# A change to a kernel

A Trainium2 kernel in raw Bass. Each change is traced through the code before it is run; then its result is given, and at the end why.

## The inputs

From the reference program:

~~~python
kernel_name = 'mk_decoder_postln_d2_seqx_r4_0cd960'
~~~

The reference program's inputs, by name, type and shape:

~~~text
x: float32 [8, 256, 512]
ctx_2048: float32 [8, 256, 512]
mask_Bx1x2048_fk1: float32 [8, 1, 512]
L0_attn_q_out: float32 [512, 512]
L0_attn_k_out: float32 [512, 512]
L0_attn_v_out: float32 [512, 512]
L0_attn_w_out: float32 [512, 512]
L0_xattn_Wq: float32 [256, 256]
L0_xattn_bq: float32 [256]
L0_xattn_Wk: float32 [256, 256]
L0_xattn_bk: float32 [256]
L0_xattn_Wv: float32 [256, 256]
L0_xattn_bv: float32 [256]
L0_ffn_W_router: float32 [512, 8]
L0_ffn_W_gate: float32 [512, 1376]
L0_ffn_W_up: float32 [512, 1376]
L0_ffn_W_down: float32 [1376, 512]
L0_ffn_sA_gate: float32 [512, 8]
L0_ffn_sB_gate: float32 [8, 1376]
L0_ffn_sA_up: float32 [512, 8]
L0_ffn_sB_up: float32 [8, 1376]
L0_ffn_sA_down: float32 [1376, 8]
L0_ffn_sB_down: float32 [8, 512]
L0_ffn_A_gate: float32 [8, 512, 8]
L0_ffn_B_gate: float32 [8, 8, 1376]
L0_ffn_A_up: float32 [8, 512, 8]
L0_ffn_B_up: float32 [8, 8, 1376]
L0_ffn_A_down: float32 [8, 1376, 8]
L0_ffn_B_down: float32 [8, 8, 512]
L0_ffn_expert_bias: float32 [8]
L1_attn_W_dq: float32 [512, 128]
L1_attn_W_uq: float32 [128, 512]
L1_attn_q_ln_g: float32 [128]
L1_attn_q_ln_b: float32 [128]
L1_attn_W_dkv: float32 [512, 128]
L1_attn_W_ukv: float32 [128, 1024]
L1_attn_kv_ln_g: float32 [128]
L1_attn_kv_ln_b: float32 [128]
L1_attn_W_o: float32 [512, 512]
L1_xattn_Wq: float32 [512, 2048]
L1_xattn_Wk: float32 [512, 512]
L1_xattn_Wv: float32 [512, 512]
L1_xattn_Wo: float32 [2048, 512]
L1_xattn_q_norm_w: float32 [128]
L1_xattn_k_norm_w: float32 [128]
L1_ffn_router_w: float32 [512, 8]
L1_ffn_gate_w: float32 [8, 512, 512]
L1_ffn_up_w: float32 [8, 512, 512]
L1_ffn_down_w: float32 [8, 512, 512]
L1_ffn_shared_gate_w: float32 [512, 512]
L1_ffn_shared_up_w: float32 [512, 512]
L1_ffn_shared_down_w: float32 [512, 512]
~~~

## The kernel

This version passes the check below. Parts that the changes do not touch are left out, as marked.

~~~python
from contextlib import ExitStack
import concourse.bass as bass
from concourse import mybir
F32 = mybir.dt.float32
BF16 = mybir.dt.bfloat16
F32R = mybir.dt.float32r
ALU = mybir.AluOpType
ACT = mybir.ActivationFunctionType
AX = mybir.AxisListType
P = 128
B = 8
T = 256
# ... lines 13 to 22 left out
        self.base, self.per, self.at, self.first = base, [0] * 8, {}, first
        for use, bank in turn:
            self.at[use] = (bank, self.per[bank])
            self.per[bank] += 1
        self.after = [n + turns * per for n, per in zip(base, self.per)]
# ... lines 28 to 37 left out
        self.after, self.now = self.last.after, self.loop
# ... lines 39 to 55 left out
def high_part_act(act, out, x):
    return act.copy(out.bitcast(F32R), x)
def subtract(engine, out, x, part):
    return engine.tensor_tensor(out.bitcast(F32R), x, part, ALU.subtract)
def split_matmul(pe, out, stationary, moving, start, stop, **more):
    pairs = [(0, 0), (0, 1), (1, 0)]
    for k, (a, b) in enumerate(pairs):
# ... lines 63 to 193 left out
def self_attention(core, name, x_src, x_dst, weights, latent):
# ... lines 195 to 216 left out
    with ExitStack() as ctx:
# ... lines 218 to 291 left out
        def _(pool):
            if latent:
# ... lines 294 to 297 left out
                for j, key in enumerate(("q_g", "kv_g")):
                    pool.dma_start(gamma[:, j:j + 1], weights[key].rearrange("(p a) -> p a", a=1)).then_inc(weights_loaded, 16)
                for j, key in enumerate(("q_b", "kv_b")):
# ... lines 301 to 316 left out
        def _(act):
            for key, w in {**whole_w, "o": w_o}.items():
                act.dma_start(w[:, :, :], weights[key].rearrange("(c p) n -> p c n", p=P)).then_inc(loaded[key], 16)
            def take_xT(turn, u, own):
                for j in range(2):
                    use = f"xT{j}.{u}"
                    wait_full(act, use, turn)
                    act.copy(xT[:, 2 * j:2 * j + 2, :], psum[uses.bank(use)][:, :].rearrange("p (c t) -> p c t", c=2))\
# ... lines 325 to 338 left out
            def sequence(turn, u, following):
# ... lines 340 to 345 left out
                for j in range(TT):
                    use = f"v{j}.{u}"
                    wait_full(act, use, turn)
                    act.copy(v[:, j, :], psum[uses.bank(use)][:, :]).then_inc(free[uses.bank(use)], 1)
# ... lines 350 to 361 left out
                def spread_out(c):
# ... lines 363 to 366 left out
                    act.copy(spread[:, c % 2, :], psum[uses.bank(use)][:, 0:T]).then_inc(free[uses.bank(use)], 1)
# ... lines 368 to 566 left out
                        ins = pe.matmul(bank[:, :], core.ident_bf[:, :], core.causal[:, :, :], start=False, stop=True)
                    else:
                        h = 4 * c + 2 * (k - 1)
                        pe.matmul(bank[:, :], qT[:, c, P:T], k_of_head[:, h:h + 2, :], start=True, stop=False)
                        ins = pe.matmul(bank[:, :].rearrange("p (h s) -> p h s", h=2)[:, :, P:T], core.ident_bf[:, :],
                                        core.causal[:, 0:2, :], start=False, stop=True)
                    done(ins, use)
                def transposes(n):
                    use, c, k = f"T{n}.{u}", n // 3, n % 3
                    wait_bank(pe, use, turn)
                    wait_free(pe, f"S{n}.{u}", turn)
                    for j in range(4):
                        ins = pe.transpose(psum[uses.bank(use)][:, j * P:(j + 1) * P],
                                           probs[:, n % 3, j * P:(j + 1) * P], core.ident[:, :])
                    done(ins, use)
                def context(c):
                    use = f"R{c}.{u}"
                    wait_bank(pe, use, turn)
                    pe.wait_ge(inverse_spread, b * 4 + (c + 1))
                    for t in range(TT):
                        ins = pe.transpose(psum[uses.bank(use)][:, t * P:(t + 1) * P],
                                           inverse_rows[:, c % 2, 4 * t:4 * t + 4, :].rearrange("p h d -> p (h d)"),
                                           core.ident[:, :])
                    done(ins, use)
                    use = f"O{c}.{u}"
                    wait_bank(pe, use, turn)
                    for k in (1, 2):
                        wait_free(pe, f"T{3 * c + k}.{u}", turn)
                    for i in range(4):
                        pe.matmul(psum[uses.bank(use)][DH * i:DH * i + DH, 0:T], v[:, 0, (4 * c + i) * DH:(4 * c + i + 1) * DH],
                                  probsT[:, c % 2, i, 0:T], start=True, stop=False)
                    for i in range(4):
                        ins = pe.matmul(psum[uses.bank(use)][DH * i:DH * i + DH, P:T], v[:, 1, (4 * c + i) * DH:(4 * c + i + 1) * DH],
                                        probsT[:, c % 2, i, T:3 * P], start=False, stop=True)
                    done(ins, use)
                for n in range(UNITS + LAG + 1):
                    if n < UNITS:
                        scores(n)
                    if LAG <= n < UNITS + LAG:
                        transposes(n - LAG)
                    m = n - LAG - 1
                    if m >= 0 and m % 3 == 2:
                        context(m // 3)
                    if n == FRONT_AT and following:
                        transpose_x(*following)
                if latent and following:
                    low_product(*following)
                for t in range(TT):
                    use = f"y{t}.{u}"
                    wait_bank(pe, use, turn)
                    if latent:
                        pe.wait_ge(loaded["o"], 16)
                        if t == 0:
                            wait_free(pe, f"O3.{u}", turn)
                    else:
                        wait_split("o")
                    for c in range(4):
                        if latent:
                            ins = pe.matmul(psum[uses.bank(use)][:, :], ctxT[:, c, t * P:(t + 1) * P], w_o[:, c, :],
                                            start=c == 0, stop=c == 3)
                            continue
                        if t == 0 and c >= 2:
                            pe.wait_ge(ctx_steps, b * 8 + (2 * c + 2))
                        ins = split_matmul(pe, psum[uses.bank(use)][:, :], [part[:, c, t * P:(t + 1) * P] for part in (ctx_high, ctx_rest)],
                                           (high_w["o"][:, c, :], rest_w["o"][:, c, :]), start=c == 0, stop=c == 3)
                    done(ins, use)
                if latent and following:
                    transpose_low(*following)
            uses.walk(pe, front, sequence)
SIZE = T
CH = SIZE // H
POS = D
PT = POS // P
PARTS = 3
PAIRS = [(0, 0), (0, 1), (1, 0), (0, 2), (1, 1), (2, 0)]
MASK_ROW = CH * len(PAIRS)
MAX_ROW = MASK_ROW + len(PAIRS)
ROWS = MAX_ROW + PARTS
SCALE = float(CH) ** -0.5
NEG = 1e6
# ... lines 647 to 656 stand in the diff
STACKED_MASK = 48
STACKED_MAX = 51
STACKED_ROWS = 53
def xattn_schedule(has_prev, own, has_next, has_second):
    steps = []
    def add(step):
        there = {"''": has_prev, "'": has_next, "+": has_second}
        for end in ("''", "'", "+"):
            if step[0].endswith(end):
                if there[end]:
                    steps.append(step)
                return
        if own:
            steps.append(step)
    for q in range(SLOTS + 4):
        if q < SLOTS:
            n = (q + UNIT_LEAD) // 2
            if q % 2 == 0:
                add(("exp", q))
# ... lines 676 to 690 stand in the diff
                add((kind + "'", (q - at) // 16 - 2))
        for step, at in ((("stats''", 0), 10), (("inverse''", 1), 18), (("stats''", 1), 49),
                         (("normalise''", 0), 57), (("inverse", 0), 50)):
            if q == at:
                add(step)
        for n in range(UNITS_IN_TAIL):
            if q == SLOTS + n:
                add(("score'", UNIT_LEAD // 2 + n))
        if q >= 5 and (q - 5) % 4 == 0:
            add(("context", (q - 5) // 4))
    return steps
def cross_attention_masked(core, name, x_src, ctx_src, x_dst, mask, mask_cols, weights):
    nc = core.nc
    def listed(tag, steps, ring):
        out = []
        for kind, n in steps:
            if kind in ("score", "score'"):
                out.append((f"{tag}{kind}{n}", (0, 2)[ring[0] % 2]))
                ring[0] += 1
            elif kind == "exp":
                out.append((f"{tag}exp{n}", (4, 5, 7)[n % 3]))
            elif kind in ("shift", "shift'", "project+", "values'"):
                out.append((f"{tag}{kind}{n}", (0, 2)[ring[0] % 2]))
                ring[0] += 1
            elif kind == "context" and n % 4 == 0:
                out.append((f"{tag}context{n // 4}", 6))
        return out
    first, lead, start, middle, without, last, end = (xattn_schedule(*there) for there in (
        (False, False, False, True), (False, False, True, True), (False, True, True, True), (True, True, True, True),
        (True, True, True, False), (True, True, False, False), (True, False, False, False)))
    ring = [0]
    before = BankUses(core.uses, listed("a", first, ring) + listed("b", lead, ring), 1)
    opening = BankUses(before.after, listed("0", start, ring) + listed("1", middle, ring), 1)
    looped = BankUses(opening.after, listed("0", middle, ring) + listed("1", middle, ring), TURNS - 2)
    ending = BankUses(looped.after, listed("0", without, ring) + listed("1", last, ring), 1)
    core.uses = ending.after
    full, free, psum = core.bank_full, core.bank_free, core.psum
    with ExitStack() as ctx:
        core.ctx_stage = ctx
        def sb(tag, shape, dtype=F32):
            return ctx.enter_context(nc.sbuf_tensor(f"{name}_{tag}", shape, dtype))
        def sem(tag):
            return core.semaphore(f"{name}_{tag}")
        def lasting_sem(tag):
            return core.ctx.enter_context(nc.semaphore(f"{name}_{tag}"))
        x = sb("x", [P, 2, TT, POS])
        z = sb("z", [P, 2, TT, POS])
        stats = sb("stats", [P, TT, 6])
        moments = sb("moments", [P, TT, 2])
        vareps = sb("vareps", [P, TT])
        rstd = sb("rstd", [P, TT])
        context = sb("context", [P, 2, TT, POS])
        target_mask = sb("target_mask", [P, 2, POS])
        out_mask = sb("out_mask", [P, 2, POS])
        source_mask = sb("source_mask", [P, B, PT])
        mask_rows = sb("mask_rows", [B, POS])
        mask_whole = sb("mask_whole", [B, 2, POS])
        mask_parts = sb("mask_parts", [B, 2, 2, POS])
        w_q = sb("w_q", [P, TT, SIZE])
        w_k = sb("w_k", [P, TT, SIZE])
        w_v = sb("w_v", [P, TT, SIZE])
        b_q = sb("b_q", [P, TT])
        b_k = sb("b_k", [P, TT])
        b_v = sb("b_v", [P, 2, SIZE])
        whole = sb("whole", [P, 2, TT, POS])
        parts = sb("parts", [P, 2, 2, TT, POS])
        stacked = [[sb(f"stacked_{w}{u}", [P, H // 2, POS]) for u in range(2)] for w in "qk"]
        v_biased = sb("v_biased", [P, 2, 2, SIZE])
        v = sb("v", [P, 2, PT, H, 2 * CH])
        minus_max = sb("minus_max", [P, 2, 4, PT])
        max_parts = sb("max_parts", [P, PT, 2, 2, 2])
        max_rows = sb("max_rows", [8, 2, POS])
        probs = sb("probs", [P, 8, POS])
        heads_out = sb("heads_out", [P, 2, POS])
        heads = sb("heads", [P, 2, POS])
        sums = sb("sums", [FOLD, 2, P])
        inverse = sb("inverse", [FOLD, 2, P])
        inverse_rows = sb("inverse_rows", [P, 2, POS])
        parts_dram = nc.dram_tensor(f"{name}_parts_dram", (2, 2, 2, SIZE, POS), F32).ap()
        mask_dram = nc.dram_tensor(f"{name}_mask_parts_dram", (2, B, len(STACKED_PAIRS), POS), F32).ap()
# ... lines 771 to 836 left out
        def _(sp):
# ... lines 838 to 852 left out
            def stack(b, u, part):
                for w in (1, 0):
                    for half in range(2):
                        for j, pair in enumerate(STACKED_PAIRS):
# ... lines 857 to 878 left out
            for w in range(2):
                for j, pair in enumerate(STACKED_PAIRS):
# ... lines 881 to 922 left out
                pool.memset(v[:, u, :, :, CH:2 * CH], 0.0).then_inc(cleared, 1)
                pool.wait_ge(cleared, 5 + 2 * u)
                pool.memset(v[:, u, :, :, CH:CH + 1], 1.0).then_inc(cleared, 1)
            def take_low(b, n):
                w, m = n // 2, n % 2
                pool.wait_ge(high_ready, b * 4 + (n + 1))
                subtract(pool, parts[:, w, 1, m, :], whole[:, w, m, :], parts[:, w, 0, m, :]).then_inc(low_ready, 1)
            def combine(b, u, n, loads):
                s = (b * 2 + n) * (COMBINE_STEPS // 2)
                pool.wait_ge(heads_read[n], b * 16 + 16)
                pool.wait_ge(inverse_loaded[n], b * 16 + 16)
                pool.tensor_tensor(heads[:, n, :], heads[:, n, :], inverse_rows[:, n, :], ALU.mult).then_inc(combine_steps, 1)
                pool.wait_ge(combine_steps, s + 1)
                pool.wait_ge(z_loaded[u], loads * 32)
                pool.tensor_tensor(heads[:, n, :], heads[:, n, :], out_mask[:, u, :], ALU.mult).then_inc(combine_steps, 1)
                pool.wait_ge(combine_steps, s + 2)
                pool.tensor_tensor(z[:, u, n, :], heads[:, n, :], z[:, u, n, :], ALU.add).then_inc(combine_steps, 1)
            def send_shift(b, u, n):
                pool.wait_ge(shift_copied, b * 4 + (n + 1))
                pool.sem_inc(pool_waited, 1)
                for half in range(2):
                    row = HALF * half + STACKED_MAX
                    pool.dma_start(stacked[0][u][row:row + 2, 2 * n:2 * n + 2, :],
                                   max_rows[4 * half:4 * half + 4, n % 2, :]).then_inc(shift_ready[n % 2], 16)
            def send_inverse(b, u, n):
                pool.wait_ge(inverted, b * 2 + (n + 1))
                pool.sem_inc(pool_waited, 1)
                pool.dma_start(inverse_dram[u, n].rearrange("h (k f) -> (h k) f", f=P), inverse[:, n, :]).then_inc(inverse_written[n], 16)
            def spread_inverse(b, u, n):
                pool.wait_ge(inverse_written[n], b * 16 + 16)
                pool.sem_inc(pool_waited, 1)
                pool.dma_start(inverse_rows[:, n, :], inverse_dram[u, n].unsqueeze(1).broadcast_to([H // 2, CH, POS]))\
                    .then_inc(inverse_loaded[n], 16)
            def run(steps, at, b, u):
                prev, own, second = ("stats''", 1) in steps, ("exp", 0) in steps, ("project+", 0) in steps
                following = ("values'", 0) in steps
                if own:
                    send_shift(b, u, 2)
                if prev:
                    send_inverse(b - 1, 1 - u, 1)
                    spread_inverse(b - 1, 1 - u, 1)
                    combine(b - 1, 1 - u, 1, at.loads(-1))
                if own:
                    send_shift(b, u, 3)
                if second:
                    for n in range(3):
                        take_low(b + 2, n)
                if following:
                    send_shift(b + 1, 1 - u, 0)
                if prev:
                    pool.wait_ge(moved, b * NORM_STEPS)
                    pool.tensor_tensor(rstd[:, :], vareps[:, :], core.minus_half[:, 0:TT], ALU.pow).then_inc(rstd_ready, 1)
                if own:
                    send_inverse(b, u, 0)
                if second:
                    take_low(b + 2, 3)
                if own:
                    spread_inverse(b, u, 0)
                if following:
                    send_shift(b + 1, 1 - u, 1)
                if own:
                    combine(b, u, 0, at.loads(0))
            every_sequence(pool, run)
        @block.scalar
        def _(act):
            act.dma_start(b_q[:, :], weights["bq"]).then_inc(constants_loaded, 16)
            act.dma_start(b_k[:, :], weights["bk"]).then_inc(constants_loaded, 16)
            act.dma_start(b_v[:, :, :], weights["bv"].rearrange("(a b n) -> a b n", a=1, b=1).broadcast_to([P, 2, SIZE]))\
                .then_inc(constants_loaded, 16)
            act.dma_start(source_mask[:, :, :], mask_cols).then_inc(constants_loaded, 16)
            act.wait_ge(constants_loaded, CONSTANTS)
            def run(steps, at, b, u):
                for kind, n in steps:
                    if kind == "exp":
                        if n >= 8:
                            c, s = divmod((n - 8) // 4, PT)
                            if s == PT - 1:
                                at.wait_full(act, f"context{c}")
                            else:
                                act.wait_ge(context_done, b * (4 * (PT - 1)) + (c * (PT - 1) + s + 1))
# ... lines 1003 to 1011 stand in the diff
                        act.sem_inc(shift_copied, 1)
                    if kind == "round+":
                        w, m = n // 2, n % 2
                        act.wait_ge(whole_ready, (b + 2) * 4 + (n + 1))
                        high_part_act(act, parts[:, w, 0, m, :], whole[:, w, m, :]).then_inc(high_ready, 1)
                    if kind == "mask'":
                        at.wait_free(act, f"values'{n}")
                        if isinstance(b, int) and b == -1:
                            act.wait_ge(cleared, 8)
                        for s in (2 * n, 2 * n + 1):
                            ins = act.activation(v[:, 1 - u, s, :, 0:CH], v_biased[:, n, s % 2, :].rearrange("p (h d) -> p h d", h=H),
                                                 ACT.Copy, scale=source_mask[:, b + 1, s:s + 1])
                        ins.then_inc(v_ready, 1)
                    if kind == "context" and n % 4 == 3:
                        c = n // 4
                        at.wait_full(act, f"context{c}")
                        if not (isinstance(b, int) and b == 0 and c < 2):
                            act.wait_ge(heads_written[c % 2], b * 32 + c // 2 * 16)
                        act.copy(heads_out[:, c % 2, :], psum[6]).then_inc(free[6], 1)
                        at.wait_free(act, f"context{c}")
                        act.sem_inc(heads_copied, 1)
            every_sequence(act, run)
        @block.vector
        def _(dve):
            dve.wait_ge(masks_loaded, 16)
            dve.tensor_scalar(mask_whole[:, 0, :], mask_rows[:, :], NEG / SCALE, None, ALU.mult).then_inc(mask_split, 1)
            dve.tensor_scalar(mask_whole[:, 1, :], mask_rows[:, :], 1.0, None, ALU.subtract).then_inc(mask_split, 1)
            dve.wait_ge(mask_split, 2)
            high_part(dve, mask_parts[:, :, 0, :], mask_whole[:, :, :]).then_inc(mask_split, 1)
            dve.wait_ge(mask_split, 3)
            subtract(dve, mask_parts[:, :, 1, :], mask_whole[:, :, :], mask_parts[:, :, 0, :]).then_inc(mask_split, 1)
            dve.wait_ge(constants_loaded, CONSTANTS)
            def run(steps, at, b, u):
                nb = b + 1
                for kind, n in steps:
                    if kind in ("score", "score'"):
                        use, h, t, c = f"{kind}{n}", n // 4 * 2, n % 4, n // 8
                        at.wait_full(dve, use)
                        dve.tensor_reduce(minus_max[:, c % 2, h % 4:h % 4 + 2, t], at.pair(use), AX.X, ALU.max, negate=True)\
                            .then_inc(free[at.bank(use)], 1)
                    if kind in ("maxima", "maxima'"):
                        owner = b if kind == "maxima" else nb
                        s = (owner * 4 + n) * 2
                        by_tile = minus_max[:, n % 2].rearrange("p (i g) t -> p t g i", g=2)
                        at.wait_free(dve, f"score{8 * n + 7}" if kind == "maxima" else f"score'{8 * n + 7}")
                        high_part(dve, max_parts[:, :, :, 0, :], by_tile).then_inc(max_steps, 1)
                        dve.wait_ge(max_steps, s + 1)
                        subtract(dve, max_parts[:, :, :, 1, :], by_tile, max_parts[:, :, :, 0, :]).then_inc(max_steps, 1)
                    if kind == "whole+":
                        w, m = n // 2, n % 2
                        at.wait_full(dve, f"project+{n}")
                        if n == 0 and not (isinstance(b, int) and b == -2):
                            dve.wait_ge(parts_written, (b + 2) * 32)
                        bank = at.bank(f"project+{n}")
                        dve.scalar_tensor_tensor(out=whole[:, w, m, :], in0=psum[bank], scalar=(b_q, b_k)[w][:, m:m + 1],
                                                 in1=target_mask[:, u, :], op0=ALU.add, op1=ALU.mult).then_inc(free[bank], 1)
                        at.wait_free(dve, f"project+{n}")
                        dve.sem_inc(whole_ready, 1)
                    if kind == "bias'":
                        at.wait_full(dve, f"values'{n}")
                        bank = at.bank(f"values'{n}")
                        dve.tensor_tensor(v_biased[:, n], psum[bank].rearrange("p (s n) -> p s n", s=2), b_v[:, :, :], ALU.add).then_inc(free[bank], 1)
                    if kind in ("inverse", "inverse''"):
                        owner = b if kind == "inverse" else b - 1
                        dve.wait_ge(sums_loaded[n], owner * 16 + 16)
                        dve.reciprocal(inverse[:, n, :], sums[:, n, :]).then_inc(inverted, 1)
                    if kind in ("stats", "stats''"):
                        owner, of = (b, u) if kind == "stats" else (b - 1, 1 - u)
                        dve.wait_ge(combine_steps, (owner * 2 + (n + 1)) * (COMBINE_STEPS // 2))
                        dve.bn_stats(stats[:, n, :], z[:, of, n, :]).then_inc(moved, 1)
                        if n == 1:
                            m = owner * NORM_STEPS
                            dve.wait_ge(moved, m + 2)
                            dve.memset(vareps[:, :], EPS).then_inc(moved, 1)
                            for t in range(TT):
                                ins = dve.bn_aggr(moments[:, t, :], stats[:, t, :])
                            ins.then_inc(moved, 1)
                            dve.wait_ge(moved, m + 4)
                            dve.tensor_scalar(vareps[:, :], moments[:, :, 1], EPS, None, ALU.add).then_inc(moved, 1)
                    if kind == "normalise''":
# ... lines 1092 to 1097 left out
        def _(pe):
            pe.wait_ge(constants_loaded, CONSTANTS)
            def run(steps, at, b, u):
                for kind, n in steps:
                    if kind in ("score", "score'"):
                        use, h, t = f"{kind}{n}", n // 4, n % 4
                        ahead = 1 if kind == "score'" else 0
                        to = u ^ ahead
                        at.wait_bank(pe, use)
                        if n in (0, 16):
                            for w in range(2):
                                pe.wait_ge(stacked_ready[w][to][n // 16], at.loads(ahead) * 8 * 16)
                        for half in range(2):
                            rows = slice(HALF * half, HALF * half + STACKED_MAX)
                            ins = pe.matmul(at.pair(use)[:, half, :], stacked[0][to][rows, h, t * P:(t + 1) * P].bitcast(F32R),
                                            stacked[1][to][rows, h, :].bitcast(F32R), start=True, stop=True)
                        ins.then_inc(full[at.bank(use)], 1)
                    if kind in ("shift", "shift'"):
                        owner = b if kind == "shift" else b + 1
# ... lines 1117 to 1191 left out
def feed_forward_lora(core, name, x_src, x_dst, weights):
# ... lines 1193 to 1205 left out
    with ExitStack() as ctx:
# ... lines 1207 to 1297 left out
        def _(act):
# ... lines 1299 to 1307 left out
            with act.Fori(0, TURNS) as turn:
                for u in range(2):
                    for j in range(2):
                        use = f"xT{j}.{u}"
                        wait_full(act, use, turn)
                        act.copy(xT[:, 2 * j:2 * j + 2, :], psum[uses.bank(use)][:, :].rearrange("p (c t) -> p c t", c=2))\
# ... lines 1314 to 1320 left out
                    act.copy(lowT[:, :, :], psum[uses.bank(use)][0:NLP, :].rearrange("p (g t) -> p g t", g=2))\
# ... lines 1322 to 1330 left out
                    act.copy(hAT[:, :], psum[uses.bank(use)][0:NLP, 0:T]).then_inc(free[uses.bank(use)], 1)
# ... lines 1332 to 1406 left out
        def _(pe):
            pe.wait_ge(first_loaded, 32)
            with pe.Fori(0, TURNS) as turn:
                for u in range(2):
# ... lines 1411 to 1431 left out
                    def dense(j):
# ... lines 1433 to 1440 left out
                        for g, (high, rest) in enumerate(((w_gate, gate_rest), (w_up, up_rest))):
# ... lines 1442 to 1445 left out
                    def low_rank(j):
# ... lines 1447 to 1449 left out
                        for g, w in enumerate((b_gate, b_up)):
# ... lines 1451 to 1549 left out
def cross_attention_grouped(core, name, x_src, ctxT_src, x_dst, half_way, weights):
# ... lines 1551 to 1564 left out
    def every_unit(engine, period):
        period(Period(before_first, 0, None, None, -1, -1, None, 1, 0), False, False, True)
        last, last_turn = before_first, 0
        for half, (opening, looped, closing) in enumerate(parts):
# ... lines 1569 to 1580 left out
    with ExitStack() as ctx:
# ... lines 1582 to 1774 left out
        def _(act):
# ... lines 1776 to 1782 left out
            def period(x_now, prev, own, following):
# ... lines 1784 to 1792 left out
                def q_out(what, of, nth):
                    square(what, of, nth)
                    act.copy(q_rows[:, int(what[-1]), :], psum[bank_of(x_now, what, of)][:, :]).then_inc(free[bank_of(x_now, what, of)], 1)
# ... lines 1796 to 1807 left out
                for n, step in enumerate(grouped_schedule(prev, own, following)):
                    left = own
                    for what, whose, h in step:
# ... lines 1811 to 1830 left out
                        elif what == "k":
                            square(what, of, of_w * 5)
                            act.copy(k_rows[:, :, :].rearrange("p t n -> p (t n)"), psum[bank_of(x_now, what, of)][:, :])\
# ... lines 1834 to 1863 left out
        def _(dve):
# ... lines 1865 to 1879 left out
            def period(x_now, prev, own, following):
# ... lines 1881 to 1892 left out
                def maxima(s):
# ... lines 1894 to 1939 left out
                for n, step in enumerate(grouped_schedule(prev, own, following)):
# ... lines 1941 to 1947 left out
                    for what, whose, h in step:
                        of = u if whose == "own" else 1 - u
                        of_w = {"prev": w - 1, "own": w, "next": w + 1}[whose]
                        if what == "S":
                            maxima(h)
# ... lines 1953 to 2008 left out
        def _(pe):
            def period(x_now, prev, own, following):
# ... lines 2011 to 2022 left out
                for n, step in enumerate(grouped_schedule(prev, own, following)):
# ... lines 2024 to 2129 left out
def mixture(core, name, x_src, x_dst, slot_x, slot_y, weights):
# ... lines 2131 to 2133 left out
    with ExitStack() as ctx:
# ... lines 2135 to 2149 left out
        before = sb("before", [P, P], BF16)
# ... lines 2151 to 2216 left out
        def _(sp):
# ... lines 2218 to 2221 left out
            for m, key in enumerate(("sg", "su", "sd")):
# ... lines 2223 to 2226 left out
            for e in range(E):
# ... lines 2228 to 2234 left out
                for m, key in enumerate(("g", "u", "d")):
# ... lines 2236 to 2286 left out
        def _(act):
            act.dma_start(router[:, :, :], weights["r"].rearrange("(c p) n -> p c n", p=P)).then_inc(router_loaded, 16)
            act.dma_start(table[:, :], weights["table"]).then_inc(router_loaded, 16)
            with act.Fori(0, NT // AT_ONCE) as some:
                for u in range(AT_ONCE):
                    act.wait_ge(first_full, some * AT_ONCE + (u + 2))
                    act.wait_ge(logits_full, some * AT_ONCE + 1)
                    act.copy(xT[:, u], psum[XT + u].rearrange("p (c t) -> p c t", c=KC)).then_inc(first_ready, 1)
            act.wait_ge(routed, 1)
            act.activation(score[:, :], top[:, :], ACT.Sigmoid).then_inc(score_ready, 1)
            def take_xT(t, u, first=False):
# ... lines 2298 to 2300 left out
                act.copy(xT[:, u], psum[XT + u].rearrange("p (c t) -> p c t", c=KC)).then_inc(xT_ready, 1)
            def step(t, u, first=False, last=False):
# ... lines 2303 to 2311 left out
                act.copy(hT[:, u], psum[XT + u].rearrange("p (c t) -> p c t", c=KC)).then_inc(hT_ready, 1)
# ... lines 2313 to 2591 left out
~~~

## The check

Each version is built for the chip and then run in the instruction-level simulator with its race detector on. The run must end, and the outputs must be finite and agree with the reference within bounds. A version can fail by a data race, a semaphore race, a deadlock, NaN or inf, wrong values, a read of memory that it has not written, or a refusal by the build. The simulator fills memory that was never written with NaN and refuses most reads of bytes that still belong to an earlier tile.

## Change 1, to the kernel above

~~~diff
--- before.py
+++ after.py
@@ -647,10 +647,13 @@
 UNIT_LEAD = 36
 UNITS_IN_TAIL = 1
 MAXIMA_AT = 12
-SHIFT_AT = 15
+SHIFT_AT = 18
+COPY_AT = 18
 SLOTS = 4 * 16
-PIECES_AT = (34, 38, 42, 51)
-VALUES_AT = (6, 19)
+PIECES_AT = (36, 40, 44, 53)
+VALUES_AT = (6, 23)
+LEAD_PIECES_AT = (0, 2, 4, 6)
+LEAD_VALUES_AT = (10, 14)
 FOLD = 32
 HALF = 64
 STACKED_PAIRS = ((0, 0), (0, 1), (1, 0))
@@ -676,15 +679,15 @@
                 add(("exp", q + 1))
             if q % 2 == 0 and q >= 2 * UNITS_IN_TAIL:
                 add(("score", n) if n < 32 else ("score'", n - 32))
-        for n, start in enumerate(PIECES_AT):
+        for n, start in enumerate(PIECES_AT if own or not has_next else LEAD_PIECES_AT):
             for kind, at in (("project+", 0), ("finish+", 0), ("whole+", 2), ("round+", 3)):
                 if q == start + at:
                     add((kind, n))
-        for n, start in enumerate(VALUES_AT):
+        for n, start in enumerate(VALUES_AT if own else LEAD_VALUES_AT):
             for kind, at in (("values'", 0), ("more'", 0), ("bias'", 2), ("mask'", 3)):
                 if q == start + at:
                     add((kind, n))
-        for kind, at in (("maxima", MAXIMA_AT), ("shift", SHIFT_AT)):
+        for kind, at in (("maxima", MAXIMA_AT), ("shift", SHIFT_AT), ("copy", COPY_AT)):
             if q in (at, at + 16):
                 add((kind, (q - at) // 16 + 2))
             if q in (at + 32, at + 48):
@@ -1003,9 +1006,8 @@
                         at.wait_full(act, f"exp{n}")
                         act.activation(probs[:, n % 8, :], psum[at.bank(f"exp{n}")], ACT.Exp, scale=SCALE)\
                             .then_inc(free[at.bank(f"exp{n}")], 1)
-                    if kind in ("shift", "shift'"):
-                        to = u if kind == "shift" else 1 - u
-                        use = f"{kind}{n}"
+                    if kind in ("copy", "copy'"):
+                        use = f"shift{n}" if kind == "copy" else f"shift'{n}"
                         at.wait_full(act, use)
                         act.copy(max_rows[:, n % 2, :], psum[at.bank(use)][0:8, :]).then_inc(free[at.bank(use)], 1)
                         at.wait_free(act, use)
~~~

### Trace

1. Hunks in order.
 - Constants: `SHIFT_AT` goes from 15 to 18, `COPY_AT = 18` is new, `PIECES_AT` becomes (36, 40, 44, 53), `VALUES_AT` becomes (6, 23), and `LEAD_PIECES_AT` and `LEAD_VALUES_AT` are new.
 - Schedule: the period with `own` false and `has_next` true (`lead`) takes the lead tables for project+/finish+/whole+/round+. Every period with `own` false takes them for values'/more'/bias'/mask'. A kind "copy" is added. This touches the order of PSUM pairs 0/1 and 2/3, `parts`, `whole`, `v_biased`, `v` and `max_parts`.
 - ACT: the copy of the shift bank into `max_rows` now answers to "copy"/"copy'". The unused `to` goes.

2. Names. `add` sends "copy" to the `own` branch and "copy'" to `has_next`, as it does for "shift". At q = 18, 34 the number is (q-18)//16+2 = 2, 3. At q = 50, 66 it is 0, 1. The q loop ends at SLOTS+3 = 67, so 66 is inside it. `listed` has no "copy" entry, but ACT builds `use = f"shift{n}" if kind == "copy" else f"shift'{n}"`, which are the names listed at "shift". Does anything still use `to`? The lines up to `act.sem_inc(shift_copied, 1)` do not. Closed.

3. Order in the tuple: shift is added before copy, in the same q. PE gets the shift and ACT gets the copy at one and the same place in the step list, as they did before. The count `b * 4 + (n + 1)` on `shift_copied` needs the order 2, 3, '0, '1 within a period, and q = 18, 34, 50, 66 gives it.

4. Is `max_parts`, a single buffer, overwritten while PE still reads it? Maxima fall at q = 12, 28, 44, 60, and each shift is six slots later. Maxima 3 (q=28) follows DVE's reduction of score 31, which waits for PE's fill at q=26, issued after shift 2 at q=18. The Trainium skill on TensorE states that matmuls start and complete in program order, so that fill shows the shift has finished reading. For maxima'0 (44), score'7 at q=42 follows shift 3 at 34. For maxima'1 (60), score'15 at 58 follows shift'0 at 50. For maxima 2 of the next period, score 23 at q=10 follows shift'1 at 66. Closed by `at.wait_free(dve, f"score{8 * n + 7}" ...`, which stands after the reductions and their `at.wait_full`.

5. Do the maxima arrive in time for exps? `send_shift` writes pairs 2n and 2n+1, four heads, so exps 16n onwards use shift n. Shift 2 at 18 serves exp 32 at q=32; shift 3 at 34 serves exp 48; shift'0 at 50 serves exp 0 of the next period; shift'1 at 66 serves exp 16. Every shift stands before its exp in PE order. The exp's wait on `shift_ready` is left out.

6. `max_rows[:, n % 2, :]` is copied again two shifts later. The visible ACT code does not wait for Pool's DMA, so the order must come through PE. Exp 0 (q=0) stands before shift 2 (18), exp 16 before shift 3 (34), exp 32 before shift'0 (50), exp 48 before shift'1 (66). With PE's wait for the DMA ahead of those exps, a new shift can fill its bank only after the old DMA landed, and ACT's `at.wait_full(act, use)` inherits that. The same distances keep two sends on one `shift_ready[n % 2]` from overlapping. The later slots widen the gap after exp 0 and exp 16.

7. Can the shared pair ring deadlock? A use waits for the one two before it. Around q=36: score'4, project0, score'5 (38), then score'6 (40) takes project0's pair. DVE's whole+0 is at 38, before score'6 in its own list. Around q=53: score'12 (52), project3, score'13 (54), score'14 (56) needs whole+3 at 55. Around q=23: score 29 (22), values'1, score 30 (24), score 31 (26) needs bias'1 at 25. At q=18: score 27, shift 2, score 28 (20), then score 29 (22) needs copy 2 at 18. At q=34 project0 (36) needs copy 3 at 34, and at q=50 project3 (53) needs copy'0 at 50. After shift'1 at q=66, the next period's score 19 and 20 stand behind copy'1. No consumer stands behind the use that needs it.

8. Loop parity: `ring` advances once per listed use, and the loop body holds the `middle` list twice, an even number, so banks repeat on each turn. The number of uses is unchanged in each period.

9. Pool's list is fixed, from send_shift 3 on: send_shift 3, take_low 0 to 2, send_shift'0, the power step, send_inverse 0, take_low 3, spread, send_shift'1, combine 0. Its sources now come at copy 34, rounds 39/43/47, copy' 50, stats'' 49, inverse 50, round 56, copy' 66. Taking each engine's list as a time line, Pool waits for nothing that needs a later Pool item.
 Copy'1 now follows ACT's context 15 (q=65), which was after it before. That step waits `heads_written[c % 2]` at b*32+16 for c=3, the write of group 1. Group 1's heads come long before, and the combine that follows send_shift'1 consumes half 0, so the write should not need it. SP's list is left out, but no cycle shows in what is printed.

10. Lead period (b=-1): project+ 0..3 at 0, 2, 4, 6; whole+ at 2, 4, 6, 8; round+ at 3, 5, 7, 9; values' at 10, 14; bias' at 12, 16; mask' at 13, 17; score' from 28. Project2 at q=4 needs whole+0 at 2; project3 needs whole+1 at 4; values'0 at 10 needs whole+2 at 6. No cycle.
 Are `whole` and `parts` overwritten early? `dve.wait_ge(parts_written, (b + 2) * 32)` is 32 for b=-1, the `first` period's writes. Those depend on Pool's four take_low of `first`, all earlier. ACT's rounds follow `whole_ready`, so they are held too. Pool in lead runs take_low 0 to 2, send_shift'0, take_low 3, send_shift'1, and its sources are all reachable.

11. The tables choose consistently: `first` has no next, so it keeps `PIECES_AT` for project+; `end` gets no project+ or values'. In `lead`, values' now follow project+. SP's guards for reloading `context` are left out; a guard on the values' use itself is unaffected, and nothing printed uses project+ as a proxy for it.

12. `v_biased[:, n]`: mask' 1 moves to 26. The next period's bias'1 (25) stands after contexts through q=21, which use all `v` tiles of that owner and hence need mask' 1. Bias'0 (8) follows values'0 (6), which PE issues after context 0 (5). PE's `v_ready` wait is left out. `v[:, 1 - u]`: values' follow all of the previous owner's contexts in PE order, and ACT waits `at.wait_free(act, f"values'{n}")` behind DVE's read. First clear: `act.wait_ge(cleared, 8)` remains. Closed.

13. Operands: the copy keeps its PSUM source, SBUF destination and [8, POS] shape. No memory grows.

14. Weighing: the changes are a retiming of matched producer and consumer lists. The riskiest new access is the copy into `max_rows` at the moved slots, closed by `at.wait_full(act, use)` together with the earlier exps on PE. The lead reorder against the unseen SP list is the remaining doubt. The forecast is a pass.

Verdict before the run: it passes the check (chance of passing: 85 in 100).

### Result

The version passed the check. It also gave the right result on a Trainium2 chip.

## Why change 1 passed

A near version deadlocked:

~~~text
DeadlockException: Deadlock detected!
simulate(): machine quiescent with 14 timeline(s) still parked — deadlock:
  Core 0: ACT waits for DVE, DVE waits for PE, PE waits for ACT.
  The program has branches, so an instruction said to be still to come may never run.
  Core 0: ACT is stuck at I-4068 (TensorCopy, kernel.py:57): x0_whole_ready (Sem149) is 8 and must be >= 9. DVE I-5819 (EventSemaphore, just before kernel.py:1052) would add 1, but comes 3 instructions after I-5814, where DVE is stuck; 15 more instructions would add to it.
[cut]
~~~

From that version to this one:

~~~diff
--- before.py
+++ after.py
@@ -651,6 +651,6 @@
 COPY_AT = 18
 SLOTS = 4 * 16
-PIECES_AT = (34, 38, 42, 51)
-VALUES_AT = (6, 19)
+PIECES_AT = (36, 40, 44, 53)
+VALUES_AT = (6, 23)
 LEAD_PIECES_AT = (0, 2, 4, 6)
 LEAD_VALUES_AT = (10, 14)
~~~

The tightest place is the two-pair ring in `listed`: score, shift, project+ and values' uses alternate between `(0, 2)[ring[0] % 2]`, so each use needs the one two before it freed.

DVE follows the step list, where a score at q precedes a whole+ at q. A project+ at q is freed at q+2. So, where a score stands every two slots, no other ring use may fall between a project+ and the next score.

The near version put project+0 and shift 3 both at q=34. The ring order was score'3, project+0, shift 3, score'4 (q=36). Score'4 then needed project+0's pair, but DVE reduces score'4 before whole+0 at 36, so neither could move. The message fits: `x0_whole_ready` is 8 and must be 9, piece 0, and DVE's increment lies behind its stuck I-5814. That I-5814 is score'4's reduction is likely, not named. That PE waits for "ACT" is likely because ACT also increments the pair's `free` semaphore.

`PIECES_AT = (36, 40, 44, 53)` gives score'4, project+0, score'5 (38), score'6 (40); whole+0 at 38 precedes the use that needs it. The rule comes from the code. `VALUES_AT` was not the cause: at 19, bias'1 at 21 precedes score 29 at 22.

The trace in hindsight. Step 7 decided it: "score'6 (40) takes project0's pair", freed by whole+0 at 38, is exactly the spacing the near version lacked. Step 7 skips values'0 at 6 and pieces at 40 and 44; recounted, they hold: bias'0 at 8 precedes score 23 at 10, whole+1 at 42 precedes score'8 at 44, whole+2 at 46 precedes score'10 at 48. Step 14 ranked `max_rows` as the riskiest place, while the near version broke in the ring. Steps 5, 6, 9, 11 and 12 rested on left-out waits or SP's list; the pass settles those doubts for the simulator, and the chip run gave the right result too.

To carry over. When steps move in a schedule that feeds a two-slot ring, list the ring uses around every moved step and check that each consumer stands, in its engine's own order, before that engine's wait on the use two places later; two producers in one slot can break this.
